# A change to a kernel

A Trainium2 kernel in raw Bass. Each change is traced through the code before it is run; then its result is given, and at the end why.

## The inputs

The reference program's inputs, by name, type and shape:

~~~text
L0_attn_x: float32 [4, 1024, 128]
L0_attn_w_qkv: float32 [384, 128]
L0_attn_b_qkv: float32 [384]
L0_attn_w_lepe: float32 [128, 1, 3]
L0_attn_b_lepe: float32 [128]
L0_ffn_g_shared: float32 [128]
L0_ffn_W1_s: float32 [2, 128, 512]
L0_ffn_b1_s: float32 [2, 512]
L0_ffn_W2_s: float32 [2, 512, 128]
L0_ffn_b2_s: float32 [2, 128]
L0_ffn_g_routed: float32 [128]
L0_ffn_W1_r: float32 [8, 128, 512]
L0_ffn_b1_r: float32 [8, 512]
L0_ffn_W2_r: float32 [8, 512, 128]
L0_ffn_b2_r: float32 [8, 128]
L0_ffn_centroids: float32 [128, 8]
~~~

## The kernel

This version passes the check below. Parts that the changes do not touch are left out, as marked.

~~~python
import concourse.bass as bass
from concourse import mybir
from contextlib import ExitStack
P = 128
C = 128
B, T = 4, 1024
NTOK = B * T
TILES = NTOK // P
BT = T // P
H, D = 16, 8
HG, J = 4, 4
GF = J * D
HID = 512
HT = HID // P
ES, ER = 2, 8
E = ES + ER
CH = 512
NCH = NTOK // CH
CT = CH // P
SCALE = float(D) ** -0.5
LN_EPS = 1e-5
RMS_EPS = 1.1920929e-07
F32 = mybir.dt.float32
F32R = mybir.dt.float32r
ALU = mybir.AluOpType
ACT = mybir.ActivationFunctionType
AX = mybir.AxisListType
def wait_apart(eng, sem, value, passed):
    eng.wait_ge(sem, value)
    eng.sem_inc(passed, 1)
class Chain:
    def __init__(self, eng, sem, base=0, passed=None):
        self.eng, self.sem, self.base, self.n, self.passed = eng, sem, base, 0, passed
    def did(self, ins):
        ins.then_inc(self.sem, 1)
        self.n += 1
        return ins
    def settle(self, apart=False):
        self.eng.wait_ge(self.sem, self.base + self.n)
        if apart:
            self.eng.sem_inc(self.passed, 1)
def prologue(nc, keep, ffn, io, psum):
    QT = BT
    EH = E // 2
    STEPS = 6
    with ExitStack() as ctx:
        def sb(name, shape, dt=F32):
            return ctx.enter_context(nc.sbuf_tensor(name, shape, dt))
        def sem(name):
            return ctx.enter_context(nc.semaphore(name))
# ... lines 51 to 81 left out
        tr_g = psum[5]
        const_in = sem("p_const_in")
        ffn_in = sem("p_ffn_in")
        passed = sem("p_passed")
# ... lines 86 to 116 left out
        def _(sp):
            x_v = io["x"].rearrange("b (t p) c -> b p t c", p=P)
            for i in range(2):
                sp.dma_start(x_q[:, i, :, :], x_v[i, :, :, :]).then_inc(x_in[i], 16)
                if i == 0:
                    sp.dma_start(ident[:, :], io["ident"]).then_inc(const_in, 16)
                    sp.dma_start(gains[:, :], io["gains"]).then_inc(const_in, 16)
                    sp.dma_start(cent[:, :], io["cent"]).then_inc(const_in, 16)
                    sp.dma_start(rank[:, :, :], io["rank"]).then_inc(const_in, 16)
                    sp.dma_start(w2_in[:, :, :], io["w2"][:, 0:EH, :]).then_inc(w2_ld, 16)
            sp.dma_start(w1_in[:, :, :], io["w1"][:, 0:EH, :]).then_inc(w1_ld, 16)
# ... lines 128 to 141 left out
        @block.gpsimd
        def _(pool):
            for h in range(2):
                pool.wait_ge(w2_ld, 16 * (h + 1))
                with pool.Fori(0, EH) as k:
                    whole = w2_in[:, bass.ds(k, 1), :].rearrange("p a n -> p (a n)")
                    hi, lo = (m[:, bass.ds(k + h * EH, 1), :].rearrange("p a n -> p (a n)")
                              for m in (ffn["w2h"], ffn["w2l"]))
                    nc.gpsimd.tensor_copy(hi, whole).then_inc(w2_hi, 1)
                    pool.wait_ge(w2_hi, k + h * EH + 1)
                    nc.gpsimd.tensor_tensor(lo, whole, hi.bitcast(F32), ALU.subtract).then_inc(w2_used, 1)
        @block.vector
        def _(dve):
            dve.sem_inc(xrT_out, 2)
            def batch(b, i, pair):
# ... lines 157 to 183 left out
                for t in range(QT):
                    nc.vector.tensor_scalar(xn_q[i][:, t, :], xb[:, t, :], mv[:, t, 0:1], rstd[:, t:t + 1],
                                            ALU.subtract, ALU.mult).then_inc(xn_ok, 1)
                assert own_steps.n == STEPS
            def low_parts(b):
                for h in range(2):
                    cols = bass.ds(b * T + h * CH, CH)
                    dve.wait_ge(xr_hi, 2 * b + h + 1)
                    nc.vector.tensor_tensor(ffn["xrl"][:, cols], tr_r[h][:, :],
                                            ffn["xrh"][:, cols].bitcast(F32), ALU.subtract).then_inc(xrT_out, 1)
            def first_lows(h):
                for k in range(EH):
                    e = h * EH + k
                    dve.wait_ge(w1_hi, e + 1)
                    nc.vector.scalar_tensor_tensor(ffn["w1l"][:, e, :], w1_in[:, k, :], gains[:, e:e + 1],
                                                   ffn["w1h"][:, e, :].bitcast(F32),
                                                   ALU.mult, ALU.subtract).then_inc(w1_used, 1)
# ... lines 201 to 207 left out
            def wide(m):
                return m.rearrange("p (t a) -> p t a", a=1).broadcast_to([P, TILES, ER])
            r = Chain(dve, route)
            dve.wait_ge(th_ok, 1)
            r.did(nc.vector.tensor_scalar(score[:, :, :], th[:, :, :], 0.5, 0.5, ALU.mult, ALU.add))
            r.settle()
            r.did(nc.vector.reduce_sum(total[:, :], score[:, :, :], axis=AX.X))
            r.settle()
            r.did(nc.vector.reciprocal(rtotal[:, :], total[:, :]))
            for k in range(2):
                src = score if k == 0 else left
                r.did(nc.vector.reduce_max(best[:, :], src[:, :, :], axis=AX.X))
                r.settle()
                r.did(nc.vector.tensor_tensor(hit[:, :, :], src[:, :, :], wide(best[:, :]), ALU.is_ge))
                r.settle()
                r.did(nc.vector.tensor_tensor(hit[:, :, :], hit[:, :, :], rank[:, :, :], ALU.mult))
                r.settle()
                r.did(nc.vector.reduce_max(best[:, :], hit[:, :, :], axis=AX.X))
                r.settle()
                r.did(nc.vector.tensor_tensor(pick[k][:, :, :], hit[:, :, :], wide(best[:, :]), ALU.is_equal))
# ... lines 228 to 240 left out
        def _(act):
            act.sem_inc(xnT_out, 2)
            def first_matrix(k, h):
                e = h * EH + k
                nc.scalar.activation(ffn["w1h"][:, bass.ds(e, 1), :].rearrange("p a n -> p (a n)"), w1_in[:, k, :],
                                     ACT.Copy, scale=gains[:, bass.ds(e, 1)]).then_inc(w1_hi, 1)
            with act.Fori(0, B // 2) as pair:
                for i in range(2):
# ... lines 249 to 254 left out
                    for t in range(QT):
                        act.wait_ge(xn_ok, QT * b + t + 1)
                        nc.scalar.activation(xr_q[i][:, t, :], xn_q[i][:, t, :], ACT.Copy,
                                             scale=rrms[:, t:t + 1]).then_inc(xr_ok, 1)
                    for h in range(2):
                        act.wait_ge(xnT_full, 2 * b + h + 1 + 4)
# ... lines 261 to 266 left out
                    if i == 1:
                        act.wait_ge(w1_ld, 16 * (pair + 1))
                        act.wait_ge(const_in, 64)
                        for k in range(EH):
                            first_matrix(k, pair)
            act.wait_ge(logit_ok, 1)
            nc.scalar.activation(th[:, :, :], logit[:, 0:TILES * ER].rearrange("p (t e) -> p t e", e=ER),
                                 ACT.Tanh, scale=0.5).then_inc(th_ok, 1)
        @block.tensor
        def _(pe):
            pe.wait_ge(const_in, 64)
            pe.sem_inc(xnT_full, 4)
            for b in range(B):
                i = b % 2
                for h in range(2):
                    pe.wait_ge(xn_ok, QT * b + 4 * (h + 1))
                    pe.wait_ge(xnT_out, 2 * b + 2)
                    for k in range(4):
                        last = nc.tensor.transpose(tr_n[h][:, k * P:(k + 1) * P], xn_q[i][:, 4 * h + k, :],
                                                   ident[:, :])
                    last.then_inc(xnT_full, 1)
                for h in range(2):
                    pe.wait_ge(xr_ok, QT * b + 4 * (h + 1))
                    pe.wait_ge(xrT_out, 2 * b + 2)
                    for k in range(4):
                        last = nc.tensor.transpose(tr_r[h][:, k * P:(k + 1) * P], xr_q[i][:, 4 * h + k, :],
                                                   ident[:, :])
                    last.then_inc(xrT_full, 1)
                pe.wait_ge(xnT_out, 2 * b + 4)
                for t in range(b * BT, (b + 1) * BT):
                    last = nc.tensor.matmul(logit[:, t * ER:(t + 1) * ER], xnT[:, t * P:(t + 1) * P], cent[:, :],
                                            start=True, stop=True)
            last.then_inc(logit_ok, 1)
            pe.wait_ge(gate_ok, 1)
            flat = gate[:, :, :].rearrange("p t e -> p (t e)")
            for h in range(2):
                nc.tensor.transpose(tr_g[:, h * P:(h + 1) * P], flat[:, h * P:(h + 1) * P],
                                    ident[:, :]).then_inc(gateT_full, 1)
def experts(nc, keep, ffn, io, psum):
    NQ = E * HT
    NY = 1 + ER
    LAG = 3
    HB = 4
    TAIL_AT, CONV_AT = 10, 22
    with ExitStack() as ctx:
        def sb(name, shape, dt=F32):
            return ctx.enter_context(nc.sbuf_tensor(name, shape, dt))
        def sem(name):
            return ctx.enter_context(nc.semaphore(name))
# ... lines 316 to 356 left out
        block = ctx.enter_context(nc.Block())
        def chunks(eng, body):
            body(0, 0, False)
            with eng.Fori(0, (NCH - 2) // 2) as pair:
                body(pair * 2 + 1, 1, True)
                body(pair * 2 + 2, 0, True)
            body(NCH - 1, 1, True)
        def gate_slot(y):
            return (y - 1) % 2
        @block.sync
        def _(sp):
# ... lines 368 to 370 left out
            def load_x(c):
                sp.dma_start(x_c[:, :, :], x_v[bass.ds(c, 1), :, :, :].rearrange("a p t c -> p (a t) c"))\
                  .then_inc(x_c_in, 16)
            def store_rest(c):
                wait_apart(sp, rest_ok, c + 1, passed)
                sp.dma_start(rest_v[bass.ds(c, 1), :, :, :].rearrange("a p t c -> p (a t) c"), rest[:, :, :])\
                  .then_inc(rest_st, 16)
            def body(c, par, tail):
                for y in range(1, NY):
                    wait_apart(sp, y_out, c * NY + (y if y <= 2 else y + 1), passed)
                    src = gate_v[bass.ds(c, 1), y - 1, :, :]
                    sp.dma_start(gates[gate_slot(y)][:, :].rearrange("p (t n) -> p t n", n=P),
                                 src.broadcast_to([P, CT, P])).then_inc(gates_in[gate_slot(y)], 16)
                    if y == 4 and tail:
                        store_rest(c - 1)
                        load_x(c)
# ... lines 387 to 390 left out
            sp.wait_ge(rest_st, 16 * (NCH + 1))
        @block.tensor
        def _(pe):
            pe.sem_inc(down_ok, HB)
            pe.sem_inc(aux_full, 2)
            def up(c, q):
                e, ht = q // HT, q % HT
                toks = bass.ds(c * CH, CH)
                m = slice(ht * P, (ht + 1) * P)
                bank = hid_ps[q % HB]
                pe.wait_ge(gelu_ok, c * NQ + q + 1)
                nc.tensor.matmul(bank[:, :], ffn["w1h"][:, e, m], ffn["xrh"][:, toks], start=True, stop=False)
                nc.tensor.matmul(bank[:, :], ffn["w1h"][:, e, m], ffn["xrl"][:, toks], start=False, stop=False)
                nc.tensor.matmul(bank[:, :], ffn["w1l"][:, e, m], ffn["xrh"][:, toks], start=False, stop=True)\
                  .then_inc(hid_full, 1)
            def down(c, par, q):
# ... lines 407 to 413 left out
                pe.wait_ge(split_ok, c * NQ + q + 1 + 2)
                nc.tensor.matmul(bank[:, :], ffn["w2h"][:, e, m], hid_hi[q % HB][:, :], start=first, stop=False)
                nc.tensor.matmul(bank[:, :], ffn["w2l"][:, e, m], hid_hi[q % HB][:, :], start=False, stop=False)
                nc.tensor.matmul(bank[:, :], ffn["w2h"][:, e, m], hid_lo[q % HB][:, :], start=False, stop=last)\
                  .then_inc(down_ok, 1)
            def tail_transposes(c):
                pe.wait_ge(tail_ok, c + 1)
                pe.wait_ge(v_ok, 2 * (c // 2) + 2)
                for bank, src in ((aux[0], silu_g), (aux[1], lepe_g)):
                    for t in range(CT):
                        last = nc.tensor.transpose(bank[:, t * P:(t + 1) * P], src[:, t * P:(t + 1) * P], ident[:, :])
                    last.then_inc(aux_full, 1)
            def v_product(b, after):
                pe.wait_ge(silu_out, after)
                pe.wait_ge(rest_ok, after)
                for h in range(2):
                    nc.tensor.matmul(aux[h][:, :], wv[:, :], xnT[:, bass.ds(b * T + h * CH, CH)],
                                     start=True, stop=True).then_inc(v_full, 1)
            def body(c, par, tail):
                for q in range(NQ + LAG):
                    if q < NQ:
                        up(c, q)
                    if q == TAIL_AT and tail:
                        tail_transposes(c - 1)
                    if q == CONV_AT and par == 0:
                        v_product(c // 2, c)
                    if q >= LAG:
                        down(c, par, q - LAG)
# ... lines 442 to 444 left out
        def _(act):
            act.sem_inc(gelu_ok, HB)
            def tanh_part(c, par):
                act.wait_ge(acc_ok, (c + 1) * ER)
                nc.scalar.activation(tanh_g[:, :], acc[par][:, :], ACT.Tanh, scale=0.5).then_inc(tanh_ok, 1)
            def silu_part(c):
                act.wait_ge(aux_full, 2 * c + 1 + 2)
                nc.scalar.activation(silu_t[:, bass.ds(c * CT, CT), :],
                                     aux[0][:, :].rearrange("p (t n) -> p t n", n=P), ACT.Copy).then_inc(silu_out, 1)
# ... lines 454 to 473 left out
        def _(dve):
# ... lines 475 to 481 left out
            def split(c, q):
                dve.wait_ge(gelu_ok, c * NQ + q + 1 + HB)
                dve.wait_ge(down_ok, c * NQ + q + 1)
                nc.vector.tensor_copy(hid_hi[q % HB][:, :], hidden[q % 2][:, :]).then_inc(hi_ok, 1)
                dve.wait_ge(hi_ok, c * NQ + q + 1)
                nc.vector.tensor_tensor(hid_lo[q % HB][:, :], hidden[q % 2][:, :], hid_hi[q % HB][:, :].bitcast(F32),
                                        ALU.subtract).then_inc(split_ok, 1)
            def output(c, par, y):
                dve.wait_ge(down_ok, c * NQ + (ES + y) * HT + HB)
                bank = y_ps[(par + y) % 2]
                if y == 0:
                    nc.vector.scalar_tensor_tensor(acc[par][:, :], bank[:, :], b2s[:, 0:1],
                                                   xnT[:, bass.ds(c * CH, CH)], ALU.add, ALU.add)\
                      .then_inc(y_out, 1)
                    return
                slot = gate_slot(y)
                dve.wait_ge(gates_in[slot], 16 * (ER // 2) * c + 16 * ((y - 1) // 2 + 1))
# ... lines 499 to 502 left out
            def rest_part(c):
                dve.wait_ge(aux_full, 2 * c + 2 + 2)
                dve.wait_ge(x_c_in, 16 * (c + 1))
                dve.wait_ge(rest_st, 16 * (c + 1))
                nc.vector.tensor_tensor(rest[:, :, :], aux[1][:, :].rearrange("p (t n) -> p t n", n=P),
                                        x_c[:, :, :], ALU.add).then_inc(rest_ok, 1)
            def convolve(b, tails):
                dve.wait_ge(v_ok, 2 * b + 2)
                dve.wait_ge(tail_ok, tails)
                nc.vector.tensor_scalar(lepe[:, :], v_pad[:, 1:T + 1], cols[:, 1:2], cols[:, 3:4],
                                        ALU.mult, ALU.add).then_inc(conv_own, 1)
                dve.wait_ge(conv_own, 2 * b + 1)
                nc.vector.scalar_tensor_tensor(lepe[:, :], v_pad[:, 0:T], cols[:, 0:1], lepe[:, :],
                                               ALU.mult, ALU.add).then_inc(conv_own, 1)
                dve.wait_ge(conv_own, 2 * b + 2)
                nc.vector.scalar_tensor_tensor(lepe[:, :], v_pad[:, 2:T + 2], cols[:, 2:3], lepe[:, :],
                                               ALU.mult, ALU.add).then_inc(conv_ok, 1)
            def body(c, par, tail):
                for q in range(NQ):
                    split(c, q)
                    if q == TAIL_AT + 2 and tail:
                        rest_part(c - 1)
                    if q == CONV_AT + 3 and par == 0:
                        convolve(c // 2, c)
                    e, ht = (q - LAG - 1) // HT, (q - LAG - 1) % HT
                    if q > LAG and ht == HT - 1 and e >= ES - 1:
                        output(c, par, e - ES + 1)
                output(c, par, NY - 1)
            chunks(dve, body)
            rest_part(NCH - 1)
        @block.gpsimd
        def _(pool):
            def add(c, par, y):
                pool.wait_ge(y_out, c * NY + y + 1 + 2)
                pool.wait_ge(acc_ok, c * ER + y - 1)
                nc.gpsimd.tensor_tensor(acc[par][:, :], acc[par][:, :], gated[gate_slot(y)][:, :],
                                        ALU.add).then_inc(acc_ok, 1)
            def tail_part(c, par):
                wait_apart(pool, tanh_ok, c + 1, passed)
                own = Chain(pool, pool_own, 2 * c)
                own.did(nc.gpsimd.tensor_scalar(tanh_g[:, :], tanh_g[:, :], 0.5, 0.5, ALU.mult, ALU.add))
                own.settle()
                pool.wait_ge(aux_full, 2 * c + 2)
                own.did(nc.gpsimd.tensor_tensor(silu_g[:, :], acc[par][:, :], tanh_g[:, :], ALU.mult))
                own.settle()
                pool.wait_ge(conv_ok, c // 2 + 2)
                nc.gpsimd.tensor_tensor(lepe_g[:, :], lepe[:, par * CH:(par + 1) * CH], silu_g[:, :],
                                        ALU.mult).then_inc(tail_ok, 1)
            def body(c, par, tail):
                if tail:
                    tail_part(c - 1, 1 - par)
                for y in range(1, NY):
                    add(c, par, y)
            chunks(pool, body)
            tail_part(NCH - 1, 1)
def attention(nc, keep, io, psum):
    N = B * HG
    KT = T // P
    QH = T // CH
    SLOTS = QH * KT * J
    GROUPS = QH * KT
    HALVES = 2 * KT * J
    SB, MB = 3, 3
    W = 3 * GF
    ROWS = 32
    HI0, SECOND, THIRD, SHIFT = 0, D, 2 * D, 3 * D
    FRONT_ROUNDS, ROUNDS = 6, 10
    LEAD = 40
    FRONT_STEPS, POOL_OUT = 12, 1
    POOL_STEPS = FRONT_STEPS + QH * POOL_OUT
    AT_SHIFT1, AT_QKV, AT_K, AT_Q, AT_SHIFT0, AT_LAST_OUT = 29, (13, 17), (45, 49), (53, 57), 61, 7
    with ExitStack() as ctx:
        def sb(name, shape, dt=F32):
            return ctx.enter_context(nc.sbuf_tensor(name, shape, dt))
        def sem(name):
            return ctx.enter_context(nc.semaphore(name))
# ... lines 579 to 593 left out
        q_raw = [sb(f"q_raw{i}", [P, T], F32R) for i in range(2)]
        k_mask = [sb(f"k_mask{i}", [P, J, T], F32R) for i in range(2)]
        q_mask = [sb(f"q_mask{i}", [P, J, T], F32R) for i in range(2)]
        q_sh = [sb(f"q_sh{i}", [P, T], F32R) for i in range(2)]
        neg_half = [sb(f"neg_half{i}", [P, KT, J, 2]) for i in range(2)]
        neg_max = sb("neg_max", [P, KT, J, 1])
        prob = [sb(f"prob{i}", [P, J, CH]) for i in range(2)]
        pv_sb = sb("pv_sb", [P, CH])
        r_sum = sb("r_sum", [P, CT, J, 1])
        attn = [sb(f"attn{i}", [P, CT, J, D]) for i in range(2)]
        rest = [sb(f"rest_a{i}", [P, KT, GF]) for i in range(2)]
        result = [sb(f"result{i}", [P, CT, GF]) for i in range(2)]
        s_ps = psum[0:SB]
        m_ps = psum[SB:SB + MB]
        pv_ps = psum[6]
        bank = psum[7]
        const_in = sem("a_const_in")
        passed = sem("a_passed")
        stage_ok = sem("a_stage_ok")
        v_pad_ok = sem("a_v_pad_ok")
        mask_ok = sem("a_mask_ok")
        dve_own = sem("a_dve_own")
        cur_ok = sem("a_cur_ok")
        round_full = sem("a_round_full")
        round_free = sem("a_round_free")
# ... lines 619 to 625 left out
        max_full = sem("a_max_full")
        max_ok = sem("a_max_ok")
        neg_ok = sem("a_neg_ok")
        shift_hi = sem("a_shift_hi")
# ... lines 630 to 632 left out
        s_full = sem("a_s_full")
        exp_ok = sem("a_exp_ok")
        pv_ok = sem("a_pv_ok")
        pv_out = sem("a_pv_out")
        rsum_ok = sem("a_rsum_ok")
        attn_ok = sem("a_attn_ok")
        res_ok = sem("a_res_ok")
        rest_in = [sem(f"a_rest_in{i}") for i in range(2)]
        res_st = [sem(f"a_res_st{i}") for i in range(2)]
        ident, xnT, silu_t = keep["ident"], keep["xnT"], keep["silu_t"]
        block = ctx.enter_context(nc.Block())
        def items(eng, body):
            for n in (-2, -1, 0):
                body(n, n % 2)
            with eng.Fori(0, (N - 4) // 2) as pair:
                body(pair * 2 + 1, 1)
                body(pair * 2 + 2, 0)
            for n in range(N - 3, N + 1):
                body(n, n % 2)
        def has(n):
            if type(n) is not int:
                return True, True, True
            return 0 <= n < N, 0 <= n + 1 < N, n + 2 < N
        def after(n):
            return type(n) is not int or 1 <= n <= N
        def operands(eng, api, f, par):
            if not (type(f) is int and f < 2):
                wait_apart(eng, pre_ok, 2 * (f - 1), passed)
            api.tensor_copy(x_cur[par][:, :], xnT[:, bass.ds((f // HG) * T, T)]).then_inc(cur_ok, 1)
            api.tensor_copy(w_cur[par][:, :], w_all[:, bass.ds(f % HG, 1), :]
                                  .rearrange("p a n -> p (a n)")).then_inc(cur_ok, 1)
        def front(eng, api, f, par, own):
            eng.wait_ge(exp_f_ok, f + 1)
            wait_apart(eng, pre_ok, 2 * (f + 1), passed)
            qk = pre[:, :, 0:2 * GF]
            flat = feat[:, :, :, :].rearrange("p t j d -> p t (j d)")
            own.did(api.tensor_scalar(flat, qk, 0.0, None, ALU.max))
            own.did(api.tensor_scalar(expd[:, :, :], expd[:, :, :], 1.0, None, ALU.min))
            api.tensor_copy(v_raw[par][:, :, :, :].rearrange("p t j d -> p t (j d)"),
                                  pre[:, :, 2 * GF:W]).then_inc(front_ok, 1)
            own.settle()
            own.did(api.tensor_tensor(flat, flat, expd[:, :, :], ALU.add))
            own.settle()
            cos_w = cosine[:, :, :].rearrange("p t (a d) -> p t a d", a=1).broadcast_to([P, KT, 2 * J, D // 2])
            sin_w = sine[:, :, :].rearrange("p t (a d) -> p t a d", a=1).broadcast_to([P, KT, 2 * J, D // 2])
            even, odd = feat[:, :, :, 0:D:2], feat[:, :, :, 1:D:2]
            for dst, src, table in ((0, even, cos_w), (1, odd, sin_w), (2, even, sin_w), (3, odd, cos_w)):
                own.did(api.tensor_tensor(rope[dst][:, :, :, :], src, table, ALU.mult))
            own.settle()
            own.did(api.tensor_tensor(turned[:, :, :, 0:D:2], rope[0][:, :, :, :], rope[1][:, :, :, :],
                                            ALU.subtract))
            own.did(api.tensor_tensor(turned[:, :, :, 1:D:2], rope[2][:, :, :, :], rope[3][:, :, :, :],
                                            ALU.add))
            own.settle(apart=True)
            if not (type(f) is int and f < 2):
                wait_apart(eng, q_sh_ok, 2 * (f - 1), passed)
            st = stage[par]
            own.did(api.tensor_copy(st[:, :, :, HI0:D].rearrange("p t j d -> p (t j) d"),
                                          turned[:, :, :, :].rearrange("p t j d -> p (t j) d")))
            own.did(api.tensor_copy(st[:, :, 0:J, THIRD:THIRD + D], turned[:, :, 0:J, :]))
            own.did(api.tensor_copy(st[:, :, J:2 * J, SECOND:SECOND + D], turned[:, :, J:2 * J, :]))
            own.settle()
            api.tensor_tensor(st[:, :, 0:J, SECOND:SECOND + D], turned[:, :, 0:J, :],
                                    st[:, :, 0:J, HI0:D].bitcast(F32), ALU.subtract).then_inc(front_ok, 1)
            api.tensor_tensor(st[:, :, J:2 * J, THIRD:THIRD + D], turned[:, :, J:2 * J, :],
                                    st[:, :, J:2 * J, HI0:D].bitcast(F32), ALU.subtract).then_inc(front_ok, 1)
            assert own.n == FRONT_STEPS
        def ahead(n, par, s):
            a, m, f = has(n)
            if s < SLOTS - LEAD:
                return (n, par, s + LEAD) if a else None
            return (n + 1, 1 - par, s + LEAD - SLOTS) if m else None
        def rounds_before(n):
            if type(n) is int and n < 1:
                return sum(len(schedule(i)) for i in range(-2, n))
            if type(n) is not int or n <= N - 2:
                return rounds_before(0) + ROUNDS * n - 1
            return rounds_before(n - 1) + len(schedule(n - 1))
        def schedule(n):
            a, m, f = has(n)
            out = []
            if f:
                out += [(AT_QKV[h], "qkv", h) for h in range(2)]
            if a:
                out += [(AT_SHIFT1, "shift", 1)]
            if a:
                out += [(SLOTS // 2 + 5, "out", 0)]
            if m:
                out += [(AT_SHIFT0, "shift", 0)]
            if f:
                out += [(AT_K[h], "k", h) for h in range(2)] + [(AT_Q[h], "q", h) for h in range(2)]
            if after(n):
                out += [(AT_LAST_OUT, "out", 1)]
            return [(*r, i) for i, r in enumerate(sorted(out, key=lambda r: r[0]))]
        def at(n, slot):
            return [(kind, part, rounds_before(n) + i) for s, kind, part, i in schedule(n) if s == slot]
        @block.sync
        def _(sp):
            for dst, src in ((w_all, "wqkv"), (bias, "bqkv"), (cosine, "cosine"), (sine, "sine")):
                sp.dma_start(dst[:, :, :], io[src]).then_inc(const_in, 16)
            rest_v = io["rest_scratch"].rearrange("(b t p) (g f) -> p b g t f", p=P, t=KT, f=GF)
            out_v = io["out"].rearrange("b (h t p) (g f) -> p b g h t f", p=P, t=CT, f=GF)
            def body(n, par):
# ... lines 736 to 742 left out
                if m:
                    wait_apart(sp, raw_ok, 4 * (n + 2), passed)
                    if a:
                        sp.wait_ge(s_full, SLOTS * n)
                    if type(n) is int and n < 1:
                        sp.wait_ge(mask_ok, 2 if n < 0 else 4)
                    for j in range(J):
                        sp.dma_start(k_mask[1 - par][j * ROWS:(j + 1) * ROWS, j, :].bitcast(F32),
                                     k_raw[1 - par][j * ROWS:(j + 1) * ROWS, :].bitcast(F32)).then_inc(kmask_in[1 - par], 16)
                if after(n):
                    store(n - 1, 1)
                if a:
                    store(n, 0)
                if f:
                    wait_apart(sp, raw_ok, 4 * (n + 3), passed)
                    if a:
                        sp.wait_ge(max_full, HALVES * (n + 1))
                    if type(n) is int and n < 0:
                        sp.wait_ge(mask_ok, 1 if par == 0 else 3)
                    for j in range(J):
                        rows = slice(j * ROWS, j * ROWS + SHIFT)
                        sp.dma_start(q_mask[par][rows, j, :].bitcast(F32),
                                     q_raw[par][rows, :].bitcast(F32)).then_inc(qmask_in[par], 16)
            def store(n, h):
                wait_apart(sp, res_ok, 2 * n + h + 1 + 2, passed)
                dst = out_v[:, bass.ds(n // HG, 1), bass.ds(n % HG, 1), h, :, :]
                sp.dma_start(dst.rearrange("p b g t f -> p (b g t) f"), result[h][:, :, :]).then_inc(res_st[h], 16)
            items(sp, body)
            for h in range(2):
                sp.wait_ge(res_st[h], 16 * (N + 1))
        @block.gpsimd
        def _(pool):
            pool.sem_inc(res_ok, 2)
            for i in range(2):
                pool.sem_inc(res_st[i], 16)
            for i in range(2):
                nc.gpsimd.memset(v_st[i][:, :, :, D:D + 1], 1.0).then_inc(v_pad_ok, 1)
                nc.gpsimd.memset(v_st[i][:, :, :, D + 1:ROWS], 0.0).then_inc(v_pad_ok, 1)
            for mask in (q_mask[0], k_mask[0]):
                nc.gpsimd.memset(mask[:, :, :].bitcast(F32), 0.0).then_inc(mask_ok, 1)
            pool.wait_ge(const_in, 64)
            pool.wait_ge(stage_ok, 4)
            def values(m, par):
                if not (type(m) is int and m < 2):
                    pool.wait_ge(pv_ok, GROUPS * (m - 1) + 2)
                wait_apart(pool, front_ok, 3 * m + 1, passed)
                nc.gpsimd.tensor_copy(v_st[par][:, :, :, 0:D].rearrange("p t j d -> p (t j) d"),
                                      v_raw[par][:, :, :, :].rearrange("p t j d -> p (t j) d")).then_inc(v_st_ok, 1)
            def combine(n, par, h, base):
                own = Chain(pool, pool_own, base, passed)
                pool.wait_ge(attn_ok, 2 * n + h + 1)
                pool.wait_ge(rest_in[par], 16 * (n // 2 + 1))
                if not (type(n) is int and n == 0):
                    pool.wait_ge(res_st[h], 16 * (n + 1))
                a_v = attn[h][:, :, :, :].rearrange("p t j d -> p t (j d)")
                gate = silu_t[:, bass.ds((n // HG) * KT + h * CT, CT), bass.ds((n % HG) * GF, GF)]
                own.did(nc.gpsimd.tensor_tensor(result[h][:, :, :], a_v, gate, ALU.mult))
                own.settle()
                nc.gpsimd.tensor_tensor(result[h][:, :, :], result[h][:, :, :],
                                        rest[par][:, h * CT:(h + 1) * CT, :], ALU.add).then_inc(res_ok, 1)
            def own_front(n):
                return has(n)[2] and not (type(n) is int and n == -2)
            def steps_of(n):
                a, m, f = has(n)
                return POOL_OUT * (after(n) + a) + FRONT_STEPS * own_front(n)
            def steps_before(n):
                if type(n) is int and n < 1:
                    return sum(steps_of(i) for i in range(-2, n))
                if type(n) is not int or n <= N - 2:
                    return steps_before(0) + POOL_STEPS * n - POOL_OUT
                return steps_before(n - 1) + steps_of(n - 1)
            def body(n, par):
                a, m, f = has(n)
                base = steps_before(n)
                if own_front(n):
                    operands(pool, nc.gpsimd, n + 2, par)
                if type(n) is int and n == -1:
                    for mask in (q_mask[1], k_mask[1]):
                        nc.gpsimd.memset(mask[:, :, :].bitcast(F32), 0.0).then_inc(mask_ok, 1)
                if after(n):
                    combine(n - 1, 1 - par, 1, base)
                    base = base + POOL_OUT
                if own_front(n):
                    front(pool, nc.gpsimd, n + 2, par, Chain(pool, pool_own, base, passed))
                    base = base + FRONT_STEPS
                if m:
                    values(n + 1, 1 - par)
                if a:
                    combine(n, par, 0, base)
                    base = base + POOL_OUT
            items(pool, body)
        @block.tensor
        def _(pe):
            pe.wait_ge(stage_ok, 4)
            pe.wait_ge(v_pad_ok, 4)
            pe.sem_inc(pv_ok, 2)
            def score(n, par, s):
                qh, kt, j = s // (KT * J), s // J % KT, s % J
                if s == 0:
                    pe.wait_ge(kmask_in[par], 16 * J * (n // 2 + 1))
                if s in (0, SLOTS // 2):
                    pe.wait_ge(q_sh_ok, 2 * n + qh + 1)
                pe.wait_ge(exp_ok, SLOTS * n + (s + 1 if s else SB))
                nc.tensor.matmul(s_ps[s % SB][:, :], k_mask[par][:, j, kt * P:(kt + 1) * P],
                                 q_sh[par][:, qh * CH:(qh + 1) * CH], start=True, stop=True).then_inc(s_full, 1)
            def weigh(n, par, g):
                kt = g % KT
                if g == 0:
                    pe.wait_ge(v_st_ok, n + 1)
                if kt == 0:
                    pe.wait_ge(pv_out, QH * n + g // KT + 1)
                pe.wait_ge(exp_ok, SLOTS * n + J * (g + 1) + SB)
                for j in range(J):
                    last = nc.tensor.matmul(pv_ps[j * ROWS:(j + 1) * ROWS, :], v_st[par][:, kt, j, :],
                                            prob[g % 2][:, j, :], start=kt == 0, stop=kt == KT - 1)
                last.then_inc(pv_ok, 1)
            def maxima(m, par, k):
                qt, j, kh = k // 2 // J, k // 2 % J, k % 2
                if k == 0:
                    pe.wait_ge(qmask_in[par], 16 * J * (m // 2 + 1))
                    pe.wait_ge(raw_ok, 4 * (m + 1))
                pe.wait_ge(max_ok, HALVES * (m + 2) + (k + 1 if k else MB))
                nc.tensor.matmul(m_ps[k % MB][:, :], q_mask[par][:, j, qt * P:(qt + 1) * P],
                                 k_raw[par][:, kh * CH:(kh + 1) * CH], start=True, stop=True).then_inc(max_full, 1)
            def rounds(n, par, slot):
                for kind, part, r in at(n, slot):
                    if kind == "qkv":
                        pe.wait_ge(cur_ok, 2 * (n + 3))
                    if kind in "kq":
                        pe.wait_ge(front_ok, 3 * (n + 3))
                    if kind == "shift":
                        pe.wait_ge(shift_ok, 2 * (n + (part == 0)) + part + 1)
                    if kind == "out":
                        pe.wait_ge(pv_out, QH * (n - part) + part + 1 + 1)
                    pe.wait_ge(round_free, r + 1)
                    for t in range(CT):
                        tile = part * CT + t
                        if kind == "qkv":
                            last = nc.tensor.matmul(bank[:, t * W:(t + 1) * W], x_cur[par][:, tile * P:(tile + 1) * P],
                                                    w_cur[par][:, :], start=True, stop=True)
                            continue
                        if kind == "out":
                            src = pv_sb[:, t * P:(t + 1) * P]
                        else:
                            st = stage[par if kind != "shift" or part == 1 else 1 - par]
                            heads = slice(J, 2 * J) if kind == "k" else slice(0, J)
                            src = st[:, tile, heads, :].rearrange("p j r -> p (j r)").bitcast(F32)
                        last = nc.tensor.transpose(bank[:, t * P:(t + 1) * P], src, ident[:, :])
                    last.then_inc(round_full, 1)
            def body(n, par):
                a, m, f = has(n)
                for s in range(SLOTS):
                    if a:
                        score(n, par, s)
                    if ahead(n, par, s):
                        maxima(*ahead(n, par, s))
                    if a and s % J == 2 and s > J:
                        weigh(n, par, s // J - 1)
                    if s == 2 and after(n):
                        weigh(n - 1, 1 - par, GROUPS - 1)
                    rounds(n, par, s)
            items(pe, body)
        @block.scalar
        def _(act):
            act.sem_inc(exp_ok, SB)
            def soften(n, par, s):
                qh, kt, j = s // (KT * J), s // J % KT, s % J
                if j == 0:
                    act.wait_ge(pv_ok, GROUPS * n + s // J + 1)
                act.wait_ge(s_full, SLOTS * n + s + 1)
                nc.scalar.activation(prob[s // J % 2][:, j, :], s_ps[s % SB][:, :], ACT.Exp, scale=SCALE)\
                  .then_inc(exp_ok, 1)
            def rounds(n, par, slot):
                for kind, part, r in at(n, slot):
                    if kind == "qkv" and part == 1:
                        act.wait_ge(pre_ok, 2 * (n + 3))
                        nc.scalar.activation(expd[:, :, :], pre[:, :, 0:2 * GF], ACT.Exp).then_inc(exp_f_ok, 1)
                    if kind in ("k", "q", "shift"):
                        act.wait_ge(round_full, r + 1)
                        other = kind == "shift" and part == 0
                        dst = {"k": k_raw, "q": q_raw, "shift": q_sh}[kind][1 - par if other else par]
                        if kind == "k" and has(n)[0]:
                            act.wait_ge(max_full, HALVES * (n + 1))
                            act.wait_ge(kmask_in[par], 16 * J * (n // 2 + 1))
                        if kind == "q" and has(n)[0]:
                            act.wait_ge(qmask_in[par], 16 * J * (n // 2 + 1))
                        nc.scalar.activation(dst[:, part * CH:(part + 1) * CH], bank[:, :], ACT.Copy)\
                          .then_inc(q_sh_ok if kind == "shift" else raw_ok, 1)
                        done = (2 * (n + (part == 0)) + part + 1) if kind == "shift" \
                            else 4 * (n + 2) + 2 * (kind == "q") + part + 1
                        act.wait_ge(q_sh_ok if kind == "shift" else raw_ok, done)
                        act.sem_inc(round_free, 1)
            def body(n, par):
                a, m, f = has(n)
                for s in range(SLOTS):
                    if a:
                        soften(n, par, s)
                    rounds(n, par, s)
            items(act, body)
        @block.vector
        def _(dve):
            dve.sem_inc(max_ok, 2 * HALVES + MB)
            dve.sem_inc(round_free, 1)
            dve.sem_inc(pv_out, 1)
            dve.wait_ge(const_in, 64)
            operands(dve, nc.vector, 0, 0)
            for i in range(2):
                nc.vector.memset(stage[i][:, :, 0:J, SHIFT:ROWS].bitcast(F32), 0.0).then_inc(stage_ok, 1)
                nc.vector.memset(stage[i][:, :, J:2 * J, SHIFT:SHIFT + 2].bitcast(F32), 1.0)
                nc.vector.memset(stage[i][:, :, J:2 * J, SHIFT + 2:ROWS].bitcast(F32), 0.0).then_inc(stage_ok, 1)
            def largest(m, par, k):
                qt, j, kh = k // 2 // J, k // 2 % J, k % 2
                dve.wait_ge(max_full, HALVES * m + k + 1)
                nc.vector.tensor_reduce(out=neg_half[par][:, qt, j, kh:kh + 1], in_=m_ps[k % MB][:, :], axis=AX.X,
                                        op=ALU.max, negate=True)\
                   .then_inc(max_ok, 1)
                if (k + 1) % (HALVES // 2) == 0:
                    h = k // (HALVES // 2)
                    ts = slice(h * CT, (h + 1) * CT)
                    dve.wait_ge(max_ok, HALVES * (m + 2) + k + 1 + MB)
                    nc.vector.tensor_tensor(neg_max[:, ts, :, :], neg_half[par][:, ts, :, 0:1],
                                            neg_half[par][:, ts, :, 1:2], ALU.min).then_inc(neg_ok, 1)
                    dve.wait_ge(neg_ok, 2 * m + h + 1)
                    hi, lo = (stage[par][:, ts, 0:J, SHIFT + i:SHIFT + i + 1] for i in range(2))
                    nc.vector.tensor_copy(hi, neg_max[:, ts, :, :]).then_inc(shift_hi, 1)
                    dve.wait_ge(shift_hi, 2 * m + h + 1)
                    nc.vector.tensor_tensor(lo, neg_max[:, ts, :, :], hi.bitcast(F32), ALU.subtract)\
                      .then_inc(shift_ok, 1)
            def rounds(n, par, slot):
                for kind, part, r in at(n, slot):
                    if kind == "qkv":
                        dve.wait_ge(round_full, r + 1)
                        f = n + 2
                        if part == 0 and not (type(n) is int and n < -1):
                            dve.wait_ge(front_ok, 3 * f)
                        wide = bias[:, bass.ds(f % HG, 1), :].broadcast_to([P, CT, W])
                        nc.vector.tensor_tensor(pre[:, part * CT:(part + 1) * CT, :],
                                                bank[:, 0:CT * W].rearrange("p (t w) -> p t w", w=W),
                                                wide, ALU.add).then_inc(pre_ok, 1)
                        dve.wait_ge(pre_ok, 2 * f + part + 1)
                        dve.sem_inc(round_free, 1)
                    if kind == "out":
                        dve.wait_ge(round_full, r + 1)
                        v = bank[:, :].rearrange("p (t j r) -> p t j r", t=CT, r=ROWS)
                        nc.vector.reciprocal(r_sum[:, :, :, :], v[:, :, :, D:D + 1]).then_inc(rsum_ok, 1)
                        item = n - part
                        dve.wait_ge(rsum_ok, 2 * item + part + 1)
                        dve.wait_ge(res_ok, 2 * (item - 1) + part + 1 + 2)
                        nc.vector.tensor_tensor(attn[part][:, :, :, :], v[:, :, :, 0:D],
                                                r_sum[:, :, :, :].broadcast_to([P, CT, J, D]),
                                                ALU.mult).then_inc(attn_ok, 1)
                        dve.wait_ge(attn_ok, 2 * item + part + 1)
                        dve.sem_inc(round_free, 1)
            def take_values(n, h):
                dve.wait_ge(pv_ok, GROUPS * n + (h + 1) * KT + 2)
                nc.vector.tensor_copy(pv_sb[:, :], pv_ps[:, :]).then_inc(pv_out, 1)
            def body(n, par):
                a, m, f = has(n)
                for s in range(SLOTS):
                    if ahead(n, par, s):
                        largest(*ahead(n, par, s))
                    if a and s == SLOTS // 2 + 2:
                        take_values(n, 0)
                    if s == 3 and after(n):
                        take_values(n - 1, 1)
                    rounds(n, par, s)
                if type(n) is int and n == -2:
                    front(dve, nc.vector, 0, 0, Chain(dve, dve_own, 0, passed))
            items(dve, body)
def build(nc, io):
    with ExitStack() as ctx:
        keep = {
            "ident": ctx.enter_context(nc.sbuf_tensor("ident", [P, P], F32)),
            "xnT": ctx.enter_context(nc.sbuf_tensor("xnT", [P, NTOK], F32)),
            "silu_t": ctx.enter_context(nc.sbuf_tensor("silu_t", [P, TILES, C], F32)),
        }
        io["gate_scratch"] = nc.dram_tensor("gate_scratch", [TILES * ER, P], F32).ap()
        io["rest_scratch"] = nc.dram_tensor("rest_scratch", [NTOK, C], F32).ap()
        with ExitStack() as c2:
            psum = [c2.enter_context(nc.psum_tensor(f"ps{i}", [P, 512], F32)) for i in range(8)]
            ffn = {k: c2.enter_context(nc.sbuf_tensor(k, [P, NTOK], F32R)) for k in ("xrh", "xrl")}
            ffn |= {k: c2.enter_context(nc.sbuf_tensor(k, [P, E, HID], F32R)) for k in ("w1h", "w1l", "w2h", "w2l")}
            small = {"b1": E * HT, "b2": E, "wv": C, "cols": 5}
            ffn |= {k: c2.enter_context(nc.sbuf_tensor(k, [P, n], F32)) for k, n in small.items()}
            prologue(nc, keep, ffn, io, psum)
            experts(nc, keep, ffn, io, psum)
        with ExitStack() as c3:
            psum = [c3.enter_context(nc.psum_tensor(f"pa{i}", [P, 512], F32)) for i in range(8)]
            attention(nc, keep, io, psum)
def kernel(**inputs):
# ... lines 1033 to 1038 left out
    def lay(x):
        return np.ascontiguousarray(x)
    w1 = np.concatenate([a["ffn_W1_s"], a["ffn_W1_r"]])
    w2 = np.concatenate([a["ffn_W2_s"], a["ffn_W2_r"]])
# ... lines 1043 to 1047 left out
    def table(f):
        return lay(f(ang).astype(np.float32).reshape(BT, P, D // 2).transpose(1, 0, 2))
    arrays = {
        "x": lay(a["attn_x"]),
# ... lines 1052 to 1055 left out
        "cent": lay(a["ffn_centroids"]),
        "gains": lay(np.stack([a["ffn_g_shared"]] * ES + [a["ffn_g_routed"]] * ER, axis=1)),
        "w1": lay(w1.transpose(1, 0, 2)),
        "w2": lay(w2.reshape(E, HT, P, C).transpose(2, 0, 1, 3).reshape(P, E, HID)),
# ... lines 1060 to 1062 left out
        "cols": lay(np.concatenate([a["attn_w_lepe"][:, 0, :], a["attn_b_lepe"][:, None],
                                    a["attn_b_qkv"][2 * C:, None]], axis=1)),
        "wqkv": lay(w.transpose(3, 1, 0, 2).reshape(C, HG, 3 * GF)),
        "bqkv": lay(np.broadcast_to(bq.transpose(1, 0, 2).reshape(1, HG, 3 * GF), (P, HG, 3 * GF))),
    }
    nc = bacc.Bacc("TRN2", target_bir_lowering=False, num_devices=1)
    io = {k: nc.dram_tensor(f"in_{k}", v.shape, mybir.dt.from_np(v.dtype), kind="ExternalInput").ap()
          for k, v in arrays.items()}
    io["out"] = nc.dram_tensor("out", (B, T, C), F32, kind="ExternalOutput").ap()
    build(nc, io)
    r = run_bass_kernel_spmd(nc, [{f"in_{k}": v for k, v in arrays.items()}], core_ids=[0])
    return r.results[0]["out"]
~~~

## The check

Each version is built for the chip and then run in the instruction-level simulator with its race detector on. The run must end, and the outputs must be finite and agree with the reference within bounds. A version can fail by a data race, a semaphore race, a deadlock, NaN or inf, wrong values, a read of memory that it has not written, or a refusal by the build. The simulator fills memory that was never written with NaN and refuses most reads of bytes that still belong to an earlier tile.

## Change 1, to the kernel above

~~~diff
--- before.py
+++ after.py
@@ -659,6 +659,7 @@
             if not (type(f) is int and f < 2):
                 wait_apart(eng, pre_ok, 2 * (f - 1), passed)
             api.tensor_copy(x_cur[par][:, :], xnT[:, bass.ds((f // HG) * T, T)]).then_inc(cur_ok, 1)
+            eng.wait_ge(const_in, 64)
             api.tensor_copy(w_cur[par][:, :], w_all[:, bass.ds(f % HG, 1), :]
                                   .rearrange("p a n -> p (a n)")).then_inc(cur_ok, 1)
         def front(eng, api, f, par, own):
@@ -697,6 +698,9 @@
             api.tensor_tensor(st[:, :, J:2 * J, THIRD:THIRD + D], turned[:, :, J:2 * J, :],
                                     st[:, :, J:2 * J, HI0:D].bitcast(F32), ALU.subtract).then_inc(front_ok, 1)
             assert own.n == FRONT_STEPS
+        assert SB == MB == 3 and SLOTS % 3 == 1
+        def turn(par, k):
+            return k + 1 + (par == 0 and k < 2)
         def ahead(n, par, s):
             a, m, f = has(n)
             if s < SLOTS - LEAD:
@@ -780,8 +784,7 @@
                 nc.gpsimd.memset(v_st[i][:, :, :, D + 1:ROWS], 0.0).then_inc(v_pad_ok, 1)
             for mask in (q_mask[0], k_mask[0]):
                 nc.gpsimd.memset(mask[:, :, :].bitcast(F32), 0.0).then_inc(mask_ok, 1)
-            pool.wait_ge(const_in, 64)
-            pool.wait_ge(stage_ok, 4)
+            pool.wait_ge(cur_ok, 2)
             def values(m, par):
                 if not (type(m) is int and m < 2):
                     pool.wait_ge(pv_ok, GROUPS * (m - 1) + 2)
@@ -842,8 +845,8 @@
                     pe.wait_ge(kmask_in[par], 16 * J * (n // 2 + 1))
                 if s in (0, SLOTS // 2):
                     pe.wait_ge(q_sh_ok, 2 * n + qh + 1)
-                pe.wait_ge(exp_ok, SLOTS * n + (s + 1 if s else SB))
-                nc.tensor.matmul(s_ps[s % SB][:, :], k_mask[par][:, j, kt * P:(kt + 1) * P],
+                pe.wait_ge(exp_ok, SLOTS * n + turn(par, s))
+                nc.tensor.matmul(s_ps[(s + par) % SB][:, :], k_mask[par][:, j, kt * P:(kt + 1) * P],
                                  q_sh[par][:, qh * CH:(qh + 1) * CH], start=True, stop=True).then_inc(s_full, 1)
             def weigh(n, par, g):
                 kt = g % KT
@@ -861,8 +864,8 @@
                 if k == 0:
                     pe.wait_ge(qmask_in[par], 16 * J * (m // 2 + 1))
                     pe.wait_ge(raw_ok, 4 * (m + 1))
-                pe.wait_ge(max_ok, HALVES * (m + 2) + (k + 1 if k else MB))
-                nc.tensor.matmul(m_ps[k % MB][:, :], q_mask[par][:, j, qt * P:(qt + 1) * P],
+                pe.wait_ge(max_ok, HALVES * (m + 2) + turn(par, k))
+                nc.tensor.matmul(m_ps[(k + par) % MB][:, :], q_mask[par][:, j, qt * P:(qt + 1) * P],
                                  k_raw[par][:, kh * CH:(kh + 1) * CH], start=True, stop=True).then_inc(max_full, 1)
             def rounds(n, par, slot):
                 for kind, part, r in at(n, slot):
@@ -910,7 +913,7 @@
                 if j == 0:
                     act.wait_ge(pv_ok, GROUPS * n + s // J + 1)
                 act.wait_ge(s_full, SLOTS * n + s + 1)
-                nc.scalar.activation(prob[s // J % 2][:, j, :], s_ps[s % SB][:, :], ACT.Exp, scale=SCALE)\
+                nc.scalar.activation(prob[s // J % 2][:, j, :], s_ps[(s + par) % SB][:, :], ACT.Exp, scale=SCALE)\
                   .then_inc(exp_ok, 1)
             def rounds(n, par, slot):
                 for kind, part, r in at(n, slot):
@@ -944,16 +947,15 @@
             dve.sem_inc(max_ok, 2 * HALVES + MB)
             dve.sem_inc(round_free, 1)
             dve.sem_inc(pv_out, 1)
-            dve.wait_ge(const_in, 64)
-            operands(dve, nc.vector, 0, 0)
             for i in range(2):
                 nc.vector.memset(stage[i][:, :, 0:J, SHIFT:ROWS].bitcast(F32), 0.0).then_inc(stage_ok, 1)
                 nc.vector.memset(stage[i][:, :, J:2 * J, SHIFT:SHIFT + 2].bitcast(F32), 1.0)
                 nc.vector.memset(stage[i][:, :, J:2 * J, SHIFT + 2:ROWS].bitcast(F32), 0.0).then_inc(stage_ok, 1)
+            operands(dve, nc.vector, 0, 0)
             def largest(m, par, k):
                 qt, j, kh = k // 2 // J, k // 2 % J, k % 2
                 dve.wait_ge(max_full, HALVES * m + k + 1)
-                nc.vector.tensor_reduce(out=neg_half[par][:, qt, j, kh:kh + 1], in_=m_ps[k % MB][:, :], axis=AX.X,
+                nc.vector.tensor_reduce(out=neg_half[par][:, qt, j, kh:kh + 1], in_=m_ps[(k + par) % MB][:, :], axis=AX.X,
                                         op=ALU.max, negate=True)\
                    .then_inc(max_ok, 1)
                 if (k + 1) % (HALVES // 2) == 0:
~~~

### Trace

1. The hunks, in order.
 - `operands`: a new `eng.wait_ge(const_in, 64)` between the copies into `x_cur[par]` and `w_cur[par]`.
 - A new assert and `turn(par, k)`, ahead of the engine bodies.
 - Pool start: the waits on `const_in` 64 and `stage_ok` 4 become `cur_ok` 2.
 - `score`: wait on `exp_ok`, and `s_ps` index `(s + par) % SB`.
 - `maxima`: wait on `max_ok`, and `m_ps` index `(k + par) % MB`.
 - `soften`: `s_ps` index.
 - DVE start: the `const_in` wait leaves, and `operands` moves behind the six stage memsets.
 - `largest`: `m_ps` index.

2. Constants. QH = 1024/512 = 2, KT = 8, J = 4, so SLOTS = 64 and HALVES = 64. SB = MB = 3 and 64 % 3 = 1, so the assert holds. `turn` adds a bool to an int: turn(0,0) = 2, turn(0,1) = 3, turn(0,2) = 3, turn(1,0) = 1, turn(1,1) = 2, turn(1,2) = 3, and otherwise k + 1. `par` is a plain int at every call, also through `1 - par` in `ahead`, so the expression builds.

3. Do writer and reader agree on the bank? `score` writes `s_ps[(s + par) % SB]` and `soften` reads the same index, both with par = n % 2: items −2, −1, 0 use `n % 2`, the loop gives 1 and 0 for 2·pair+1 and 2·pair+2, and the tail 13 to 16 uses `n % 2`. For `maxima` and `largest`, both take their arguments from `ahead`, so m and par match: item 0 begins in body −1 at slot 24 with par 0. All four index sites were changed.

4. Is a score bank free when it is rewritten? `act.sem_inc(exp_ok, SB)` puts 3 ahead, so a wait of 64n + v means that 64n + v − 3 exponentials are finished.
 - Item 0: s = 0, 1, 2 wait 2, 3, 3, met by the start value. s = 3 waits 4, so exponential 0, the former user of bank 0, is done.
 - Par 0 to par 1 (item 0 to 1): slots 61, 62, 63 of item 0 used banks 1, 2, 0. Item 1 at s = 0 takes bank 1 and needs 62 finished; it waits 65, which is 62. s = 1 takes bank 2, waits 66, 63 finished, so slot 62 is out. s = 2 takes bank 0, waits 67, 64 finished, so slot 63 is out.
 - Par 1 to par 0 (item 1 to 2): slots 61, 62, 63 used banks 2, 0, 1. Item 2 at s = 0 takes bank 0, needs 127 finished, waits 130, which is 127. s = 1 takes bank 1, needs 128, waits 131, which is 128. s = 2 takes bank 2, needs 126 and waits for 128.
 - A middle slot, s = 30: wait 64n + 31 gives 64n + 28 finished, indices to 27, and slot 27 was the last user.
 - Last item 15, par 1: s = 63 waits 64·15 + 64, so slot 60 is finished.
 The counts are exact, so PE never writes a bank under ACT's read. The Trainium skill's PSUM page calls such an overlap on one bank and quadrant a hardware error; these waits rule it out.

5. The same for maxima. `dve.sem_inc(max_ok, 2 * HALVES + MB)` puts 131 ahead, and the wait is 64(m + 2) + turn, so 64m + turn − 3 reductions are finished. That is step 4's arithmetic with HALVES = 64. First item: 130 is asked, 131 stands. Consecutive items are contiguous: k = 40 to 63 of m in slots 0 to 23, then k = 0 of m + 1 at slot 24. The last is m = 15, k = 63 in body 15, waiting 64·17 + 64, so k = 60 is out. The increments come from DVE alone, whose queue the PSUM page calls strict FIFO, as it does ACT's.

6. Did the stronger wait at s = 0 protect something else? `k_mask` rewriting has its own `sp.wait_ge(s_full, SLOTS * n)`; `q_sh` rewriting sits on ACT behind its `s_full` waits; `k_raw` and `q_mask` wait on `max_full`; `prob` is guarded by `pv_ok` and by the `exp_ok` wait in `weigh`. None leans on the removed strength. The new waits are nowhere met later than the old ones at s = 0, and s = 1 of a par 0 item waits 3 where it waited 2: the extra one is exponential 63 of the former item. Could that hang? ACT's soften 63 needs `s_full` of slot 63, which PE has already issued, and `pv_ok` for group 15 was tested at its slot 60. No cycle.

7. `const_in` on DVE. The stage memsets read no constants. `operands(dve, ...)` copies `xnT`, filled by the earlier phase, then waits 64 before reading `w_all`. `bias` in `rounds` and `cosine`, `sine` in `front` come after that wait on DVE. The four DMAs are the first on sp and wait for nothing, so 64 arrives.

8. `const_in` on pool. Readers of constants are `operands` and `front`; `own_front` guards both, and in one body `operands` goes first. At n = −1 the wait stands before `w_cur[1]`. `combine` and `values` read none of those four tensors. Later trips find 64 at once and nothing increments it again.

9. Is `cur_ok` still ordered with two incrementing engines? DVE adds 2 for f = 0, pool adds 2 for each f from 1. PE waits `2 * (n + 3)`: 2 at n = −2, 4 at n = −1. Formerly `stage_ok` 4 implied the DVE copies; with the memsets now first it would not. The replacement `pool.wait_ge(cur_ok, 2)` stands before pool's first copy, so only DVE's increments can meet 2.

10. Does pool need `stage_ok`? Its writes to `stage[1]` cover columns below SHIFT = 24, while the memsets cover 24 to 32. Moreover `front` waits on `pre_ok`, which DVE raises later on its in-order queue. PE, which reads whole rows, keeps `pe.wait_ge(stage_ok, 4)`. The new pool wait depends on DVE, which depends only on sp's first DMAs, so start-up cannot lock.

11. The lines left out of the sp body and the declarations of `x_cur`, `w_cur` and `pre_ok` do not decide any step. No operand changes engine, memory or shape.

12. Weighing. The riskiest access is `score` at s = 1 of a par 0 item, taking bank 1 right after slot 63 of the former item used it; `turn(0, 1)` = 3 closes it by requiring all 64n exponentials. The riskiest ordering, `cur_ok` from two engines, is closed by `pool.wait_ge(cur_ok, 2)`. No fault was found, so the forecast is that the version passes.

Verdict before the run: it passes the check (chance of passing: 94 in 100).

### Result

The version passed the check.

## Why change 1 passed

A near version failed with a semaphore race:

~~~text
SemaphoreRace: PE (I-5555) waits for semaphore $160 a_cur_ok >= 2, which can be met by DVE (I-10102) (incremented it to 1), Pool (I-5104) (incremented it to 2) and also by Pool (I-5104) (incremented it to 2), Pool (I-5106) (incremented it to 4): on hardware the wait may pass after either.
~~~

From that version to this one:

~~~diff
--- before.py
+++ after.py
@@ -785,5 +785,5 @@
             for mask in (q_mask[0], k_mask[0]):
                 nc.gpsimd.memset(mask[:, :, :].bitcast(F32), 0.0).then_inc(mask_ok, 1)
-            pool.wait_ge(stage_ok, 4)
+            pool.wait_ge(cur_ok, 2)
             def values(m, par):
                 if not (type(m) is int and m < 2):
~~~

It most easily breaks at start-up. DVE now issues the six stage memsets before `operands(dve, nc.vector, 0, 0)`, so `stage_ok` 4 no longer implies that its two copies are done. `cur_ok` counts without naming its incrementer: DVE adds 2 for f = 0 and Pool adds 2 for f = 1, while PE waits `2 * (n + 3)`, which is 2 at n = -2. `pool.wait_ge(cur_ok, 2)` precedes Pool's first copy, so only DVE can supply the first two.

The near version differs in that one line and has `pool.wait_ge(stage_ok, 4)`. Its message says PE's wait for 2 can be met by DVE to 1 and Pool to 2, or by Pool alone. PE could then use `x_cur[0]` or `w_cur[0]` before DVE has finished writing them (chip effect not run). The kernel before the change was safe with `stage_ok` because the copies preceded the memsets on DVE's queue, strict FIFO by the Trainium skill's PSUM page. The rule behind the message, where every increment is by 1 as on `cur_ok`: an increment that a wait does not count must be ordered after that wait or after the increments that it counts.

The bank rotation also holds: at s = 1 of a par 0 item, `turn` gives 3, so 64n exponentials are finished before bank 1 is reused.

The trace in hindsight. The forecast was right. Step 9 decided it: it asks whether `cur_ok` stays ordered with two incrementers, notes that `stage_ok` 4 would no longer imply the copies, and closes the doubt with `pool.wait_ge(cur_ok, 2)`. The near version's message confirms exactly that danger.

In step 4, item 2 needs 127, 128 and 126 finished and its waits give 127, 128 and 128; in step 5, the first `max_ok` wait asks 130 where 131 stands.

The pass agrees with steps 4 to 6 on bank reuse in the simulator, and with steps 7, 8 and 10 on the moved `const_in` and dropped `stage_ok` waits. Step 7's remark that the earlier phase fills `xnT` rests partly on lines left out.

To carry over. When start-up work is reordered on one engine, check every wait elsewhere that relied on the old order by implication; where two engines increment one semaphore, check that each increment that a waiter does not count is ordered after the increments that it counts, or after its wait.
